# A change to a kernel

A Trainium2 kernel in raw Bass. Each change is traced through the code before it is run; then its result is given, and at the end why.

## The inputs

From the reference program:

~~~python
kernel_name = 'mk_gnn_ffn_d2_gnn_r16_f707b8'
~~~

The reference program's inputs, by name, type and shape:

~~~text
x: float32 [3125, 256]
src: int32 [100000]
dst: int32 [100000]
edge_attr_64: float32 [100000, 64]
L0_gnn_W1: float32 [320, 512]
L0_gnn_b1: float32 [512]
L0_gnn_W2: float32 [512, 256]
L0_gnn_b2: float32 [256]
L0_ffn_gate_w: float32 [256, 16]
L0_ffn_gate_b: float32 [16]
L0_ffn_w1: float32 [16, 256, 512]
L0_ffn_w2: float32 [16, 256, 512]
L0_ffn_w3: float32 [16, 512, 256]
L1_gnn_W: float32 [256, 256]
L1_gnn_b: float32 [256]
L1_ffn_attention_mask: float32 [8, 1, 1, 256]
L1_ffn_wr: float32 [256, 1]
L1_ffn_br: float32 [1]
L1_ffn_w1: float32 [256, 1024]
L1_ffn_b1: float32 [1024]
L1_ffn_w2: float32 [1024, 256]
L1_ffn_b2: float32 [256]
~~~

## The kernel

This version passes the check below. Parts that the changes do not touch are left out, as marked.

~~~python
from contextlib import ExitStack
import concourse.bass as bass
from concourse import mybir
ALU = mybir.AluOpType
ACT = mybir.ActivationFunctionType
AX = mybir.AxisListType
F32 = mybir.dt.float32
BF16 = mybir.dt.bfloat16
F16 = mybir.dt.float16
I32 = mybir.dt.int32
U32 = mybir.dt.uint32
N = 3125
NT = 25
D = 256
NE = 100000
E0 = 782
EL = NE - 127 * E0
EC = 784
CH = 782
SL = 1848
SLP = 1920
NSB = SLP // 128
NB8 = SL // 8
KT = 44
KR = 126
GE = 1024
NG = 98
NQ = NG + NT - 1
# ... lines 29 to 34 stand in the diff
NS = 64
SC = 1024
PADNODE = 4095
# ... lines 38 to 53 left out
HB = 28600
# ... lines 55 to 62 left out
PAIRS = [[p[i:i + 2] for i in range(0, len(p), 2)] for p in PASSES]
ALL_PAIRS = [pr for p in PAIRS for pr in p]
NP_ = len(ALL_PAIRS)
TBANK = [7] * 10 + [7, 0, 1]
# ... lines 67 to 73 stand in the diff
    def __call__(self, shape, dt=F32):
        n = 1
        for s in shape:
            n *= s
        words = n if dt not in (BF16, F16) else (n + 1) // 2
        assert self.at + words <= HB, (self.at, words)
        v = self.arena[:, self.at:self.at + words]
        self.at += words
        if dt in (BF16, F16):
            v = v.bitcast(dt)[:, 0:n]
        elif dt != F32:
            v = v.bitcast(dt)
        if len(shape) == 2:
            v = v.rearrange("p (a b) -> p a b", b=shape[1])
        elif len(shape) == 3:
            v = v.rearrange("p (a b c) -> p a b c", b=shape[1], c=shape[2])
        return v
class Lane:
    def __init__(self, e):
        self.e, self.got, self.n, self.at = e, {}, {}, None
    def wait_ge(self, sem, val):
        if val > self.got.get(sem.name, 0):
            self.e.wait_ge(sem, val)
            self.got[sem.name] = val
    def done(self, ins, sem):
        ins.then_inc(sem, 1)
        self.n[sem.name] = self.n.get(sem.name, 0) + 1
        self.at = (sem, self.n[sem.name])
        return self.at
    def hold(self):
        if self.at:
            self.wait_ge(*self.at)
def bc(ap, axis, n):
    v = ap.unsqueeze(axis)
    shape = list(v.shape)
    shape[axis] = n
    return v.broadcast_to(shape)
def row(v):
    return v.rearrange("(a n) -> a n", a=1)
# ... lines 113 to 124 left out
def program(nc, x, src, dst, attr, gW1, gb1, gW2, gb2, gate_w, gate_b, ew1, ew2, ew3,
            cW, cb, amask, wr, br, fw1, fb1, fw2, fb2, out):
    ctx = ExitStack()
    with ctx:
        def sb(name, shape, dt=F32):
            return ctx.enter_context(nc.sbuf_tensor(name, shape, dt))
# ... lines 131 to 134 left out
        PS = [ctx.enter_context(nc.psum_tensor(f"ps{i}", [128, 512], F32)) for i in range(8)]
        X = sb("X", [128, NT, D])
        XB = sb("XB", [128, NT, D])
        ident = sb("ident", [128, 128])
        iof = sb("iof", [128, 128])
        iop = sb("iop", [128, 1])
        tri = sb("tri", [128, 128])
        ones = sb("ones", [128, 128])
# ... lines 143 to 148 left out
        agg = wkb[:, 0:NT * 65].rearrange("p (t f) -> p t f", f=65)
# ... lines 150 to 175 left out
        iob4 = sb("iob4", [128, 128, 4], BF16)
# ... lines 177 to 182 left out
        notfirst = sb("notfirst", [128, NX, NT], BF16)
        upto = sb("upto", [128, 128], BF16)
        onesb = sb("onesb", [128, 128], BF16)
        io64f = sb("io64f", [128, NS])
        ones16 = sb("ones16", [128, 128], F16)
        padt = sb("padt", [1, 128], I32)
        gf = sb("gf", [128, 1], I32)
        gst = sb("gst", [128, 1])
        cf = sb("cf", [128, 7], I32)
        cst = sb("cst", [128, 7])
        ioc = sb("ioc", [128, 7])
        ioj = sb("ioj", [128, NSB])
# ... lines 195 to 202 stand in the diff
        late = sb("late", [128, NR])
        slo = sb("slo", [128, EC], BF16)
        shi = sb("shi", [128, EC], BF16)
        cn = sb("cn", [128, NT])
        ei = sb("ei", [128, NS], I32)
        newx = sb("newx", [128, NS], I32)
        tok_out = sb("tok_out", [128, NS], U32)
        arena = sb("arena", [128, HB])
        xt_d = nc.dram_tensor("xt_scr", [NT * 128, D], F32).ap()
        y2_d = nc.dram_tensor("y2_scr", [NT * 256, D], F32).ap()
        a_d = nc.dram_tensor("a_scr", [SL * 75 * 128], F16).ap()
        xh_d = nc.dram_tensor("xh_scr", [NT * 128, D], F32).ap()
        x3_d = nc.dram_tensor("x3_scr", [NT * 128, D], F32).ap()
        y_d = nc.dram_tensor("y_scr", [NT * 128, 512], F16).ap()
        dc_d = nc.dram_tensor("dc_scr", [CH * 128], I32).ap()
# ... lines 218 to 242 stand in the diff
        Df = Cut(arena, ca.at + GE)([GE])
        oh = ca([DB * 2, 128, 4], BF16)
        ringb = ring.bitcast(BF16).rearrange("p a (r f two) -> p a r f two", two=2, f=64)
        r1b = r1.bitcast(BF16).rearrange("p a (r f two) -> p a r f two", two=2, f=64)
        ringf = ring.rearrange("p a (r f) -> p a r f", f=64)
        r1f = r1.rearrange("p a (r f) -> p a r f", f=64)
# ... lines 249 to 270 stand in the diff
        mx = ca([NT, 8])
        mi = ca([NT, 8], U32)
        HT = ca([2, 4, 512])
        mlp_end = ca.at
        ca = Cut(arena, mlp_end)
        idb = ca([NT, 2], BF16)
        M = ca([NX, NT, 2], BF16)
# ... lines 278 to 280 left out
        end = ca([NX])
        base = ca([NX])
        slot = ca([NT * 2])
        cmp = ca([NS, NX])
# ... lines 285 to 290 left out
        ca = Cut(arena, weights_at)
# ... lines 292 to 296 left out
        ca = Cut(arena)
        xsb = ca([4, D])
        xT = ca([2, D])
        hs = ca([HID])
        hid = ca([2, HID])
# ... lines 302 to 316 left out
        ca = Cut(arena)
# ... lines 318 to 327 left out
        ca = Cut(arena)
# ... lines 329 to 339 left out
        one = ca([8])
# ... lines 341 to 357 left out
        ld_gf, ld_cf, ld_src, ld_w0, ld_w1, ld_f, ld_cw, ld_x = (
            sem("ld_" + n) for n in ("gf", "cf", "src", "w0", "w1", "f", "cw", "x"))
        st_dp, st_dc, st_zero, ld_D, ld_DS = (sem(n) for n in ("st_dp", "st_dc", "st_zero", "ld_D", "ld_DS"))
# ... lines 361 to 372 left out
        g_iota = sem("g_iota")
        (a_seg, a_cry, a_sum, a_sq, a_rs0, a_xh0, a_xt, a_ct, a_ht, a_rs1, a_xh1, a_xt1, a_exp, a_cols, a_deg, a_cw, a_xT, a_silu, a_adj,
         a_rs2, a_xn, a_yh, a_ct2, a_rs3, a_xh3, a_xt3, a_h3, a_scl) = (sem("a_" + n) for n in (
            "seg", "cry", "sum", "sq", "rs0", "xh0", "xt", "ct", "ht", "rs1", "xh1", "xt1", "exp", "cols", "deg", "cw", "xT", "silu", "adj",
            "rs2", "xn", "yh", "ct2", "rs3", "xh3", "xt3", "h3", "scl"))
        (v_own, v_once, v_pad, v_goff, v_cmp, v_drel, v_r1, v_oh, v_lo, v_agg, v_ohl, v_x1, v_ag1, v_nm1, v_lg, v_ex,
         v_hid, v_yb, v_onehot, v_c2, v_ag2, v_nm2, v_yl, v_ev, v_x3, v_ag3, v_nm3, v_res, v_cnt3,
         v_y) = (sem("v_" + n) for n in (
# ... lines 381 to 389 stand in the diff
            cut0 = (NG - 1) * GE
            e.wait_ge(v_pad, 1)
            eng.dma_start(gf[1:NG - 1, :], dst[GE:cut0].rearrange("(g c) -> g c", c=GE)[:, 0:1],
                          allow_slow_non_contiguous=True).then_inc(ld_gf, 16)
            eng.dma_start(gf[NG - 1:NG, :], row(dst[cut0:cut0 + 1])).then_inc(ld_gf, 16)
            eng.dma_start(dp_d[0:cut0].rearrange("(p c) -> p c", c=GE),
                          dst[0:cut0].rearrange("(p c) -> p c", c=GE)).then_inc(st_dp, 16)
            eng.dma_start(row(dp_d[cut0 + PADS:NG * GE]), row(dst[cut0:NE])).then_inc(st_dp, 16)
            e.wait_ge(g_iota, 1)
            eng.dma_start(row(dp_d[cut0:cut0 + PADS]), neg1[:, :]).then_inc(st_dp, 16)
            e.wait_ge(v_pad, 2)
            for k in range(6):
                eng.dma_start(cf[:, k:k + 1], dst[k * 16384:(k + 1) * 16384].rearrange("(p c) -> p c", c=128)[:, 0:1],
                              allow_slow_non_contiguous=True).then_inc(ld_cf, 16)
# ... lines 404 to 425 stand in the diff
            eng.dma_start(cWn, cW.rearrange("(k p) n -> p k n", p=128)).then_inc(ld_cw, 16)
            for g in GROUPS:
                a, b = g[0], g[-1] + 1
                e.wait_ge(a_xh1, b)
                eng.dma_start(xt_d[a * 128:b * 128, :].rearrange("(t p) d -> p t d", p=128), XB[:, a:b, :]).then_inc(st_xt, 16)
            def expert_weights(i):
                s, m = i % NW, lane_slot(i)
                e.wait_ge(v_once, V_EI)
                e.wait_ge(v_once, V_SLOT)
                e.wait_ge(p_h2, i - NW + 1)
                fresh = eng.value_load(newx[0:1, m:m + 1], min_val=0, max_val=1)
                with eng.If(fresh):
                    r = eng.value_load(ei[0:1, m:m + 1], min_val=0, max_val=NX - 1)
                    eng.dma_start(W1[:, s, :, :], ev1[:, bass.ds(r * 2, 2), :]).then_inc(ld_e1[s], 16)
                    r = eng.value_load(ei[0:1, m:m + 1], min_val=0, max_val=NX - 1)
                    eng.dma_start(W2[:, s, :, :], ev2[:, bass.ds(r * 2, 2), :]).then_inc(ld_e2[s], 16)
# ... lines 442 to 444 left out
                e.wait_ge(p_y, i - NW + 1)
                e.wait_ge(p_once, P_IDS)
                fresh = eng.value_load(newx[0:1, m:m + 1], min_val=0, max_val=1)
                with eng.If(fresh):
                    r = eng.value_load(ei[0:1, m:m + 1], min_val=0, max_val=NX - 1)
                    eng.dma_start(W3[:, s, :, :], ev3[:, bass.ds(r * 4, 4), :]).then_inc(ld_e3[s], 16)
# ... lines 451 to 459 left out
            def adjacency(n, k):
# ... lines 461 to 464 left out
                e.wait_ge(p_deg, NCS)
                if o + AB0 >= NAB:
                    e.wait_ge(p_adj, SL // 4)
# ... lines 468 to 488 left out
            def pairs_in(g):
# ... lines 490 to 493 left out
                e.wait_ge(p_y, NS)
                e.wait_ge(p_adj, SL // 4)
# ... lines 496 to 523 left out
        def pool_program(eng):
            e = Lane(eng)
            def iota(ap, pattern, sem_, base=0, cm=0):
# ... lines 527 to 555 stand in the diff
                                   bass.IndirectOffsetOnAxis(ap=gpi[0:NQ, 0:1], axis=0)).then_inc(ld_D, 16)
            e.wait_ge(v_once, V_IDX)
            e.wait_ge(st_dc, 96)
            for into, frm in ((Dg, dc_d), (Sg, sc_d)):
                for k in range(NSB):
                    e.wait_ge(p_seg, 3 * (k + NSB * (into is Sg)))
                    eng.indirect_dma_start(into[:, k, :], None, frm.rearrange("(i c) -> i c", c=128),
                                           bass.IndirectOffsetOnAxis(ap=cidx[:, k:k + 1], axis=0)).then_inc(ld_DS, 16)
            def tokens(i):
                m = lane_slot(i)
                e.wait_ge(v_once, V_IDS)
                e.wait_ge(st_xt, 16 * NGR)
                e.wait_ge(p_xT, i - 3)
                eng.indirect_dma_start(xsb[:, i % 4, :], None, xt_d,
                                       bass.IndirectOffsetOnAxis(ap=tok_in[:, m:m + 1], axis=0)).then_inc(ld_xs[i % 4], 16)
# ... lines 571 to 580 left out
            for k in range(KT):
# ... lines 582 to 584 left out
                for i in range(NEV):
                    e.wait_ge(st_A[i], 16 * len(range(i, (SL + 15) // 16, NEV)))
                eng.indirect_dma_start(yv[0:KR, k, :], None, y_d[0:y_rows(k), :],
                                       bass.IndirectOffsetOnAxis(ap=yidx[0:KR, k:k + 1], axis=0)).then_inc(ld_yv[k % NYV], 16)
            def results(g):
                a, b = g[0], g[-1] + 1
                e.wait_ge(v_res, b)
                eng.dma_start(xh_d[a * 128:b * 128, :].rearrange("(t p) d -> p t d", p=128), XB[:, a:b, :]).then_inc(st_x3, 16)
                eng.dma_start(x3_d[a * 128:b * 128, :].rearrange("(t p) d -> p t d", p=128), X[:, a:b, :]).then_inc(st_x3, 16)
                f = min(b, NT - 1)
                if a < f:
                    eng.dma_start(out[a * 128:f * 128, :].rearrange("(t p) d -> p t d", p=128), X[:, a:f, :]).then_inc(st_out, 16)
                if b == NT:
                    eng.dma_start(out[(NT - 1) * 128:N, :], X[0:N - (NT - 1) * 128, NT - 1, :]).then_inc(st_out, 16)
            for pr in ALL_PAIRS:
                results(pr)
            def pull(r, into, frm, sem_):
                e.wait_ge(v_once, V_GID)
                e.wait_ge(st_x3, 16 * 2 * NP_)
                e.wait_ge(p_k, KT * len(PASSES))
                eng.indirect_dma_start(into[:, r, :], None, frm,
                                       bass.IndirectOffsetOnAxis(ap=gid[:, r:r + 1], axis=0)).then_inc(sem_, 16)
# ... lines 607 to 611 left out
            for r in range(NR):
                e.wait_ge(v_y, r + 1)
                e.wait_ge(v_once, V_SID)
                e.wait_ge(st_out, 16 * (NP_ + 1))
                eng.indirect_dma_start(
                    out, bass.IndirectOffsetOnAxis(ap=sid[:, r:r + 1], axis=0), x3g[:, r, :], None,
# ... lines 618 to 624 stand in the diff
            eng.dma_start(w1a, gW1[0:64, :]).then_inc(ld_w0, 16)
            eng.dma_start(w1b, gW1[64:320, :].rearrange("(k p) n -> p k n", p=128)).then_inc(ld_w0, 16)
            eng.dma_start(w2g, gW2.rearrange("(k p) n -> p k n", p=128)).then_inc(ld_w0, 16)
            eng.dma_start(b1g[:, :], gb1.rearrange("(c p) -> p c", p=128), allow_slow_non_contiguous=True).then_inc(ld_w0, 16)
            eng.dma_start(b2g[:, :], row(gb2).broadcast_to([128, D])).then_inc(ld_w0, 16)
            eng.dma_start(gw[:, :, :], gate_w.rearrange("(k p) n -> p k n", p=128)).then_inc(ld_w0, 16)
            eng.dma_start(gb[:, :], row(gate_b).broadcast_to([128, NX])).then_inc(ld_w0, 16)
            eng.dma_start(cbr[:, :], row(cb).broadcast_to([128, D])).then_inc(ld_w1, 16)
            eng.dma_start(wrr[:, :], wr.rearrange("d o -> o d").broadcast_to([128, D])).then_inc(ld_w1, 16)
# ... lines 634 to 652 stand in the diff
                    eng.activation(XB[:, t, :], X[:, t, :], ACT.Identity, scale=1.0 / D,
                                   accum_out=mv[:, t, 0:1]).then_inc(a_sum, 1)
                if 44 <= m < 44 + NT:
                    t = m - 44
                    e.wait_ge(v_once, V_NM0)
# ... lines 658 to 660 left out
                if m == 44 + NT:
                    e.wait_ge(a_sq, NT)
                    eng.activation(rs[:, :], mv[:, :, 1], ACT.Sqrt, bias=epsc[:, 0:1], scale=1.0 / D).then_inc(a_rs0, 1)
                if 84 <= m < 84 + NT:
                    e.wait_ge(v_once, V_SHIFT0)
# ... lines 666 to 668 left out
            def turned(gi):
                if gi < NGR:
                    n = 128 * len(GROUPS[gi])
                    e.wait_ge(p_tp, gi + 1)
                    e.wait_ge(p_hid, 4 * (gi - 1))
                    e.wait_ge(v_agg, gi + 1)
                    eng.activation(CT[0:64, gi % 2, 0:n], PS[7][0:64, 0:n], ACT.Identity).then_inc(a_ct, 1)
            def gate_in(gi, c):
                if 0 <= gi < NGR:
                    n = 128 * len(GROUPS[gi])
                    e.wait_ge(p_gt, 2 * gi + c + 1)
                    if gi:
                        e.wait_ge(p_gm, GROUPS[gi][0])
                    eng.activation(XT1[:, c, 0:n], PS[c][:, 0:n], ACT.Identity).then_inc(a_xt1, 1)
            turned(0)
            for gi in range(NGR + 2):
                if gi < NGR:
                    n = 128 * len(GROUPS[gi])
                    for c in range(4):
                        e.wait_ge(p_hid, 4 * gi + c + 1)
                        if gi > 1:
                            e.wait_ge(p_out, GROUPS[gi - 2][-1] + 1)
# ... lines 691 to 709 left out
            e.wait_ge(p_out, NT)
            e.wait_ge(p_hid, 4 * NGR)
            eng.dma_start(f1, fw1.rearrange("(k p) n -> p k n", p=128)).then_inc(ld_f, 16)
            eng.dma_start(f2, fw2.rearrange("(k p) n -> p k n", p=128)).then_inc(ld_f, 16)
            for h in range(2):
                to = (CB, BB)[h]
                for q in range(4):
                    n = min(512, SLP - 512 * q)
                    e.wait_ge(p_cols, 4 * h + q + 1)
                    eng.activation(to[:, 512 * q:512 * q + n], PS[4 + q % 2][:, 0:n], ACT.Identity).then_inc(a_cols, 1)
            e.wait_ge(p_once, P_CW)
            eng.activation(cWT[:, :, :], PS[7][:, :].rearrange("p (a b) -> p a b", b=256), ACT.Identity).then_inc(a_cw, 1)
            def tokens_turned(i):
                e.wait_ge(p_xT, i + 1)
# ... lines 724 to 736 left out
            for i in range(NS):
# ... lines 738 to 740 left out
                e.wait_ge(p_h1, i + 1)
# ... lines 742 to 744 left out
            e.wait_ge(v_once, V_DEG)
            eng.activation(dinv[:, :], dinv[:, :], ACT.Sqrt).then_inc(a_deg, 1)
            for gi, g in enumerate(COMB):
# ... lines 748 to 752 left out
                for t in g:
                    normalize(t, a_xn)
                    e.wait_ge(a_xn, t + 1)
                    e.wait_ge(p_y, NS)
                    e.wait_ge(p_h2, NS)
                    eng.activation(yhl[:, t, 0:256], XB[:, t, :], ACT.Identity, scale=YS).then_inc(a_yh, 1)
            for q, pr in enumerate(ALL_PAIRS):
                a, b, n = pr[0], pr[-1] + 1, 128 * len(pr)
                for t in pr:
                    e.wait_ge(v_ev, t + 1)
                    eng.activation(XB[:, t, :], XB[:, t, :], ACT.Identity, scale=dinv[:, t:t + 1]).then_inc(a_scl, 1)
# ... lines 764 to 766 left out
                eng.activation(CT2[:, q % 2, :, 0:n], PS[TBANK[q]][:, :].rearrange("p (c n) -> p c n", c=2)[:, :, 0:n],
                               ACT.Identity).then_inc(a_ct2, 1)
# ... lines 769 to 774 left out
            def selected_turned(gi):
                n = 128 * len(GROUPS3[gi])
                for c in range(2):
                    e.wait_ge(p_xt3, 2 * gi + c + 1)
                    e.wait_ge(p_h3, 8 * (gi - 1))
                    e.wait_ge(p_k, KT * len(PASSES))
                    eng.activation(XT3[:, gi % 2, c, 0:n], PS[c][:, 0:n], ACT.Identity).then_inc(a_xt3, 1)
# ... lines 782 to 792 left out
        def vector_program(eng):
            e = Lane(eng)
            def own(ins):
                e.done(ins, v_own)
# ... lines 797 to 805 left out
                e.done(eng.scalar_tensor_tensor(nm[:, a:b], mv[:, a:b, 0], -1.0, rs[:, a:b], ALU.mult, ALU.mult), sem_)
            e.done(eng.memset(gf[:, :], 0), v_pad)
# ... lines 808 to 831 stand in the diff
            own(eng.tensor_copy(gpi[0:NQ, :], gq[0:NQ, :]))
            e.done(eng.scalar_tensor_tensor(hp128[0:NQ, :], iop[0:NQ, :], 1.0, gq[0:NQ, :], ALU.mult, ALU.subtract), v_once)
            own(eng.tensor_scalar(tmp, PS[7][:, 0:NQ], -1.0, None, ALU.add))
            e.hold()
            e.done(eng.tensor_scalar(goff, tmp, 128.0, float(LASTROW), ALU.mult, ALU.min), v_goff)
            own(eng.tensor_tensor(hq, ioq, tmp, ALU.subtract))
            e.hold()
# ... lines 839 to 844 stand in the diff
            e.hold()
            own(eng.tensor_scalar(cf[:, :], cf[:, :], 2731, None, ALU.mult))
            e.hold()
# ... lines 848 to 918 stand in the diff
                    rest_one(k + 2)
                e.wait_ge(p_seg, k - DB + 2)
                e.done(eng.tensor_tensor(oh[:, 2 * s:2 * s + 4, :, :], bc(iob4[:, :, :], 1, 4),
                                         bc(drel[:, k:k + 2, :].rearrange("p k (g r) -> p (k g) r", r=4), 2, 128),
# ... lines 923 to 926 left out
                if k == 40:
                    e.wait_ge(a_sum, NT)
                    e.hold()
                    e.done(eng.tensor_scalar(nm[:, :], mv[:, :, 0], -1.0, None, ALU.mult), v_once)
                if k == 80:
                    e.wait_ge(a_rs0, 1)
                    e.hold()
# ... lines 934 to 949 stand in the diff
                e.hold()
                e.done(eng.tensor_tensor(agg[:, a:b, 0:64], agg[:, a:b, 0:64], bc(cn[:, a:b], 2, 64), ALU.mult), v_agg)
            for gi in range(NGR + 2):
                if 0 < gi <= NGR:
# ... lines 954 to 958 left out
                    for t in g:
                        e.wait_ge(p_out, t + 1)
# ... lines 961 to 965 left out
                if 0 <= gi - 2 < NGR:
                    g = GROUPS[gi - 2]
                    e.wait_ge(p_gm, g[-1] + 1)
# ... lines 969 to 976 left out
                if gi == 3:
                    e.wait_ge(ld_DS, 16 * 2 * NSB)
# ... lines 979 to 991 left out
            e.wait_ge(p_once, P_POS)
# ... lines 993 to 1155 left out
            for n in range(len(PASSES)):
# ... lines 1157 to 1160 left out
                e.wait_ge(p_k, KT * (n + 1))
# ... lines 1162 to 1175 left out
            own(eng.tensor_scalar(jk[:, 1:2], padc[:, :], -3.0e38, None, ALU.mult))
            def pads_last(ap):
# ... lines 1178 to 1184 stand in the diff
            e.done(eng.tensor_scalar(vv, wm, 0.0, 0.0, ALU.is_ge, ALU.add, accum_out=cnt3[:, 0:1]), v_cnt3)
            e.wait_ge(p_tot, 1)
            own(eng.tensor_scalar(one[:, 2:3], PS[5][:, 0:1], float(KEEP), None, ALU.is_lt))
            e.hold()
            own(eng.tensor_scalar(one[:, 0:1], one[:, 2:3], -2.0, 1.0, ALU.mult, ALU.add))
            own(eng.tensor_scalar(one[:, 1:2], one[:, 2:3], float(N - 2 * KEEP + 1), float(KEEP), ALU.mult, ALU.add))
# ... lines 1191 to 1217 left out
            e.wait_ge(p_once, P_TWO)
# ... lines 1219 to 1249 left out
            e.wait_ge(p_once, P_RID)
# ... lines 1251 to 1272 left out
                    e.done(eng.scalar_tensor_tensor(x3g[:, r, :], yz[:, r % 2, :], wg[:, r:r + 1], x3g[:, r, :],
                                                    ALU.mult, ALU.add), v_y)
# ... lines 1275 to 1306 stand in the diff
                    e.wait_ge(v_r1, k + 1)
                    eng.matmul(z[:, 0:64], hot, r1b[:, s, r, :, 1], start=False, stop=False)
                    e.wait_ge(ld_ring[m % RA], 16 * (m // RA + 1))
                    ins = eng.matmul(z[:, 0:64], hot, ringb[:, m % RA, r, :, 1], start=False, stop=(m == 0 and r == 7))
                if m:
# ... lines 1312 to 1317 stand in the diff
                for j, t in enumerate(tiles):
                    ins = eng.transpose(PS[bank][0:parts, j * 128:(j + 1) * 128], src_of(t), ident[:, :])
# ... lines 1320 to 1332 left out
            for gi in range(NGR + 2):
                if gi < NGR:
                    n, s = 128 * len(GROUPS[gi]), gi % 2
                    for c in range(4):
                        z = PS[3 + c % 2]
                        e.wait_ge(a_ht, 4 * gi + c - 1)
                        e.wait_ge(a_xt, GROUPS[gi][-1] + 1)
# ... lines 1340 to 1343 left out
                        eng.matmul(z[:, 0:n], w1a[:, c * 128:(c + 1) * 128], CT[0:64, s, 0:n], start=False,
                                   stop=True).then_inc(p_hid, 1)
                        if c == 1:
                            turned(gi + 1)
                if 0 < gi <= NGR:
                    g, s = GROUPS[gi - 1], (gi - 1) % 2
                    for j, t in enumerate(g):
# ... lines 1351 to 1355 left out
                        ins.then_inc(p_out, 1)
# ... lines 1357 to 1363 left out
                if 0 <= gi - 2 < NGR:
                    g = GROUPS[gi - 2]
                    e.wait_ge(v_lg, gi - 2)
                    for j, t in enumerate(g):
# ... lines 1368 to 1371 left out
                        ins.then_inc(p_gm, 1)
            e.wait_ge(v_once, V_M)
# ... lines 1374 to 1376 left out
            ins.then_inc(p_once, 1)
            e.wait_ge(v_once, V_COLS)
# ... lines 1379 to 1585 left out
~~~

## The check

Each version is built for the chip and then run in the instruction-level simulator with its race detector on. The run must end, and the outputs must be finite and agree with the reference within bounds. A version can fail by a data race, a semaphore race, a deadlock, NaN or inf, wrong values, a read of memory that it has not written, or a refusal by the build. The simulator fills memory that was never written with NaN and refuses most reads of bytes that still belong to an earlier tile. The race detector takes semaphore waits and drains, with what follows from them, as order. Queue order serves between TensorE's matmuls and transposes, except in the row-tile case below; on another engine it does not order a compute instruction's write after an earlier compute instruction's read, whatever the distance. It also counts as data races, when nothing orders them, two engines on one PSUM bank and 32-partition quadrant, reads included; two matmuls from different row tiles of one tiling mode into one bank and quadrant; and two Pool instructions in which different Q7 cores both read or both write the same 16 partitions, the cores being counted from each operand's start partition. A wait on an engine's compute instruction covers its earlier compute instructions. Most reads of SBUF or PSUM bytes last written under another tensor's name are refused, padding included.

## Change 1, to the kernel above

~~~diff
--- before.py
+++ after.py
@@ -29,6 +29,7 @@
 LASTROW = (NE - GE) // 8
 PADS = NG * GE - NE
 RA = 8
+G_ALL = 23
 DB = 6
 NX = 16
 HID = 512
@@ -67,7 +68,7 @@
 OBANK = [3] * 5 + [6] * 5 + [6, 2, 7]
 (V_CST, V_STA, V_DF, V_IDX, V_NM0, V_SHIFT0, V_COLS, V_M, V_SLOT, V_SLOT1, V_SLOT2, V_EI, V_IDS, V_DEG, V_DINV, V_TWO, V_RID,
  V_GID, V_SID) = range(1, 20)
-P_STA, P_UB, P_POS, P_CW, P_IDS, P_TWO, P_RID = range(1, 8)
+P_STA, P_CNT, P_ROW, P_POS, P_CW, P_IDS, P_TWO, P_RID = range(1, 9)
 class Cut:
     def __init__(self, arena, at=0):
         self.arena, self.at = arena, at
@@ -195,8 +196,6 @@
         us1 = sb("us1", [128, NSB])
         n75 = sb("n75", [128, NSB])
         cidx = sb("cidx", [128, NSB], U32)
-        m42 = sb("m42", [128, 42])
-        rmod = sb("rmod", [128, 1])
         nod = sb("nod", [128, KT])
         yidx = sb("yidx", [128, KT], U32)
         tab = sb("tab", [128, 8, 15], I32)
@@ -218,25 +217,22 @@
         sc_d = nc.dram_tensor("sc_scr", [CH * 128], I32).ap()
         dp_d = nc.dram_tensor("dp_scr", [NG * GE], I32).ap()
         ca = Cut(arena)
-        azf = ca([512])
-        early = ca.at
+        azf = ca([D])
         srci, s1, s2 = (ca([EC], I32) for _ in range(3))
-        big = ca([NT, NQ])
-        store = Cut(arena, early)([NQ, 65])
-        ca = Cut(arena, early + NQ * 65)
+        flags = ca([7, SLP], F16)
         ioq = ca([NQ])
         cmpg = ca([NQ])
         gq = ca([1])
         gpi = ca([1], U32)
         hp128 = ca([1])
         hq = ca([NQ])
+        hqi = ca([NQ], I32)
         keep = ca([NQ])
         goff = ca([NQ], I32)
-        qlast = ca([NT], I32)
+        tmp = ca([NQ])
+        carry = ca([2, 65])
         r1 = ca([DB, 512])
         drel = ca([NQ, 8], BF16)
-        tmp = ca([NQ])
-        ioh = ca([NT])
         ring = ca([RA, 512])
         lo = ca([DB, 8, 65], BF16)
         Di = Cut(arena, ca.at)([GE], I32)
@@ -249,22 +245,17 @@
         Dr = Df[0:NQ, :].rearrange("q (p r) -> q r p", r=8)
         attr_v = attr.rearrange("(a r) f -> a (r f)", r=8)
         TOP = HB - 3 * SLP
-        io16j = Cut(arena, TOP - SLP // 2)([SLP], F16)
-        assert ca.at <= TOP - SLP // 2
+        assert ca.at <= TOP
+        io16j = Cut(arena, TOP)([SLP], F16)
         ca = Cut(arena, TOP)
         Hg = ca([NSB, 128], I32)
         Dg = ca([NSB, 128], I32)
         Sg = ca([NSB, 128], I32)
-        carry = Cut(arena, TOP - SLP // 2)([2, 65])
-        cmpc = Cut(arena, TOP)([2, SLP], F16)
-        prod = Cut(arena, TOP + SLP)([SLP])
-        ub = Cut(arena, TOP + 2 * SLP)([SLP])
         Cf = Dg.bitcast(F32)
         Bf = Sg.bitcast(F32)
         ca = Cut(arena, 10240)
         cWn = ca([2, D])
         weights_at = ca.at
-        assert early + NQ * 65 <= weights_at
         CT = ca([2, 512])
         XT1 = ca([2, 512])
         lg = ca([NT, NX])
@@ -381,9 +372,9 @@
             "own", "once", "pad", "goff", "cmp", "drel", "r1", "oh", "lo", "agg", "ohl", "x1", "ag1", "nm1", "lg", "ex",
             "hid", "yb", "onehot", "c2", "ag2", "nm2", "yl", "ev", "x3", "ag3", "nm3", "res", "cnt3",
             "y"))
-        (p_once, p_drel, p_seg, p_deg, p_xt, p_tp, p_hid, p_out, p_gt, p_gm, p_xT, p_h1, p_h2, p_y, p_cmp,
+        (p_once, p_drel, p_seg, p_deg, p_xt, p_tp, p_hid, p_out, p_gt, p_gm, p_xT, p_h1, p_h2, p_y,
          p_cols, p_adj, p_k, p_t3, p_conv, p_tot, p_xt3, p_h3, p_y3) = (sem("p_" + n) for n in (
-            "once", "drel", "seg", "deg", "xt", "tp", "hid", "out", "gt", "gm", "xT", "h1", "h2", "y", "cmp",
+            "once", "drel", "seg", "deg", "xt", "tp", "hid", "out", "gt", "gm", "xT", "h1", "h2", "y",
             "cols", "adj", "k", "t3", "conv", "tot", "xt3", "h3", "y3"))
         def sync_program(eng):
             e = Lane(eng)
@@ -404,22 +395,13 @@
             eng.dma_start(cf[0:13, 6:7], dst[6 * 16384:6 * 16384 + 13 * 128].rearrange("(p c) -> p c", c=128)[:, 0:1],
                           allow_slow_non_contiguous=True).then_inc(ld_cf, 16)
             eng.dma_start(cf[13:14, 6:7], row(dst[781 * 128:781 * 128 + 1])).then_inc(ld_cf, 16)
-            e.wait_ge(v_pad, 3)
-            eng.dma_start(srci[0:127, 0:E0], src[0:127 * E0].rearrange("(p c) -> p c", c=E0)).then_inc(ld_src, 16)
-            eng.dma_start(srci[127:128, 0:EL], src[127 * E0:NE].rearrange("(p c) -> p c", c=EL)).then_inc(ld_src, 16)
-            cut1 = (CH - 1) * 128
-            for d_, s_ in ((dc_d, dst), (sc_d, src)):
-                eng.dma_start(d_[0:cut1].rearrange("(p c) -> p c", c=1408),
-                              s_[0:cut1].rearrange("(p c) -> p c", c=1408)).then_inc(st_dc, 16)
-                eng.dma_start(row(d_[cut1:NE]), row(s_[cut1:NE])).then_inc(st_dc, 16)
-                e.wait_ge(g_iota, 3)
-                eng.dma_start(row(d_[NE:CH * 128]), padt[:, 0:CH * 128 - NE]).then_inc(st_dc, 16)
             e.wait_ge(v_goff, 1)
             for k in range(NQ):
                 e.wait_ge(p_seg, k - RA + 1)
                 r = eng.value_load(goff[0:1, k:k + 1], min_val=0, max_val=LASTROW)
                 eng.dma_start(ring[:, k % RA, :], attr_v[bass.ds(r, 128), :]).then_inc(ld_ring[k % RA], 16)
                 if k == 40:
+                    e.wait_ge(g_iota, G_ALL)
                     for j in range(2):
                         eng.dma_start(y2_d[j * NT * 128 + N:(j + 1) * NT * 128, :], azf[0:NT * 128 - N, 0:D]).then_inc(st_zero, 16)
             e.wait_ge(v_agg, NGR)
@@ -527,29 +509,28 @@
                 eng.iota(ap, pattern=pattern, base=base, channel_multiplier=cm,
                          allow_small_or_imprecise_dtypes=True).then_inc(sem_, 1)
             eng.memset(neg1[:, :], -1).then_inc(g_iota, 1)
-            eng.memset(azf, 0.0).then_inc(g_iota, 1)
-            eng.memset(padt[:, :], PADNODE).then_inc(g_iota, 1)
-            iota(iof[:, :], [[1, 128]], g_iota)
             iota(iop[:, :], [[0, 1]], g_iota, cm=1)
             iota(ioq, [[1, NQ]], g_iota)
-            iota(ioh, [[1, NT]], g_iota)
+            iota(iof[:, :], [[1, 128]], g_iota)
             iota(ioc[:, :], [[128, 7]], g_iota, cm=1)
+            iota(io16j, [[1, SLP]], g_iota)
+            eng.memset(padt[:, :], PADNODE).then_inc(g_iota, 1)
+            iota(iob4[:, :, :], [[1, 128], [0, 4]], g_iota)
             iota(ioj[:, :], [[128, NSB]], g_iota, cm=1)
-            iota(io16j, [[1, SLP]], g_iota)
-            iota(m42[:, :], [[-3, 42]], g_iota, cm=1)
+            iota(nod[:, :], [[KR, KT]], g_iota, base=3, cm=1)
+            eng.memset(azf, 0.0).then_inc(g_iota, 1)
             iota(io16[:, :], [[1, NX]], g_iota)
             iota(io25[:, :], [[128, NT]], g_iota)
             iota(iob25[:, :], [[1, NT]], g_iota)
-            iota(iob4[:, :, :], [[1, 128], [0, 4]], g_iota)
             iota(iob2[:, :, :], [[1, 128], [0, 2]], g_iota)
             iota(io64[:, :], [[128, NS]], g_iota)
             iota(iop1[:, :], [[0, 1]], g_iota, base=1, cm=1)
             iota(iotk[:, :, :], [[1, NT], [NT, 2]], g_iota)
-            eng.memset(notfirst[:, :, :], 1.0).then_inc(g_iota, 1)
-            e.wait_ge(g_iota, 20)
+            eng.memset(notfirst[:, :, 1:NT], 1.0).then_inc(g_iota, 1)
             eng.memset(notfirst[:, :, 0:1], 0.0).then_inc(g_iota, 1)
             iota(tab[:, 7, :], [[1, 15]], g_iota, base=1)
             iota(late[:, :], [[128, NR]], g_iota, cm=1)
+            eng.memset(onesb[:, :], 1.0).then_inc(g_iota, 1)
             e.wait_ge(v_once, V_STA)
             e.wait_ge(st_dp, 48)
             eng.indirect_dma_start(Di[0:NQ, :], None, dp_d.rearrange("(g c) -> g c", c=GE),
@@ -618,7 +599,14 @@
                     bounds_check=N - 1, oob_is_err=False).then_inc(st_fin, 16)
         def scalar_program(eng):
             e = Lane(eng)
-            e.wait_ge(ld_cf, 128)
+            e.wait_ge(v_goff, 1)
+            cut1 = (CH - 1) * 128
+            for d_, s_ in ((dc_d, dst), (sc_d, src)):
+                eng.dma_start(d_[0:cut1].rearrange("(p c) -> p c", c=1408),
+                              s_[0:cut1].rearrange("(p c) -> p c", c=1408)).then_inc(st_dc, 16)
+                eng.dma_start(row(d_[cut1:NE]), row(s_[cut1:NE])).then_inc(st_dc, 16)
+                e.wait_ge(g_iota, 7)
+                eng.dma_start(row(d_[NE:CH * 128]), padt[:, 0:CH * 128 - NE]).then_inc(st_dc, 16)
             eng.dma_start(X[:, 0:NT - 1, :], x[0:(NT - 1) * 128, :].rearrange("(t p) d -> p t d", p=128)).then_inc(ld_x, 16)
             e.wait_ge(v_pad, 4)
             eng.dma_start(X[0:N - (NT - 1) * 128, NT - 1, :], x[(NT - 1) * 128:N, :]).then_inc(ld_x, 16)
@@ -634,19 +622,25 @@
             eng.dma_start(brr[:, :], br.rearrange("(a n) -> a n", a=1).broadcast_to([128, 1])).then_inc(ld_w1, 16)
             eng.dma_start(fb1c[:, :], fb1.rearrange("(c p) -> p c", p=128), allow_slow_non_contiguous=True).then_inc(ld_w1, 16)
             eng.dma_start(fb2r[:, :], row(fb2).broadcast_to([128, D])).then_inc(ld_w1, 16)
+            e.wait_ge(v_pad, 3)
+            eng.dma_start(srci[0:127, 0:E0], src[0:127 * E0].rearrange("(p c) -> p c", c=E0)).then_inc(ld_src, 16)
+            eng.dma_start(srci[127:128, 0:EL], src[127 * E0:NE].rearrange("(p c) -> p c", c=EL)).then_inc(ld_src, 16)
             def normalize(t, sem_):
                 eng.activation(XB[:, t, :], X[:, t, :], ACT.Identity, bias=nm[:, t:t + 1],
                                scale=rs[:, t:t + 1]).then_inc(sem_, 1)
             def x_turned(t):
                 e.wait_ge(p_xt, t + 1)
-                eng.activation(XB[:, t, :], PS[4 + t % 2][:, 0:256], ACT.Identity).then_inc(a_xt, 1)
-            e.wait_ge(v_once, V_IDX)
+                eng.activation(XB[:, t, :], PS[7][:, 0:256], ACT.Identity).then_inc(a_xt, 1)
+            e.wait_ge(v_goff, 2)
             for m in range(NQ):
+                window = eng.value_load(hqi[0:1, m:m + 1], min_val=0, max_val=NT - 1)
                 e.wait_ge(p_seg, m + 1)
                 if m + 1 < NQ:
-                    eng.activation(carry[:, m % 2, :], PS[m % 4][:, 0:65], ACT.Identity,
+                    eng.activation(carry[:, m % 2, :], PS[4 + m % 3][:, 0:65], ACT.Identity,
                                    scale=keep[:, m + 1:m + 2]).then_inc(a_cry, 1)
-                eng.activation(store[:, m, :], PS[m % 4][:, 0:65], ACT.Identity).then_inc(a_seg, 1)
+                e.wait_ge(a_seg, m)
+                eng.activation(agg[:, bass.ds(window, 1), :].rearrange("p a b -> p (a b)"), PS[4 + m % 3][:, 0:65],
+                               ACT.Identity).then_inc(a_seg, 1)
                 if 8 <= m < 8 + NT:
                     t = m - 8
                     e.wait_ge(ld_x, 32)
@@ -808,24 +802,24 @@
             e.done(eng.memset(cf[:, :], PADNODE), v_pad)
             e.done(eng.memset(srci[:, EL:EC], PADNODE), v_pad)
             e.done(eng.memset(X[:, NT - 1, :], 0.0), v_pad)
+            own(eng.memset(ones[:, :], 1.0))
             own(eng.memset(ones16[:, :], 1.0))
-            own(eng.memset(ones[:, :], 1.0))
             own(eng.memset(epsc[:, :], LNEPS))
-            e.wait_ge(g_iota, 21)
+            e.wait_ge(g_iota, 3)
+            e.wait_ge(ld_gf, 32)
+            e.hold()
+            own(eng.memset(gf[0:1, :], 0))
+            e.hold()
+            own(eng.tensor_scalar(gf[:, :], gf[:, :], 7, None, ALU.logical_shift_right))
+            e.hold()
+            own(eng.tensor_tensor(gst[:, :], gf[:, :], iop[:, :], ALU.add))
+            e.hold()
+            e.done(eng.tensor_scalar(cmpg[0:NG, :], ioq[0:NG, :], gst[0:NG, 0:1], None, ALU.is_ge), v_cmp)
+            e.wait_ge(g_iota, 4)
             own(eng.tensor_scalar(ident[:, :], iof[:, :], iop[:, 0:1], None, ALU.is_equal))
             own(eng.tensor_scalar(tri[:, :], iof[:, :], iop[:, 0:1], None, ALU.is_gt))
-            own(eng.memset(onesb[:, :], 1.0))
             own(eng.tensor_scalar(upto[:, :], iof[:, :], iop[:, 0:1], -1.0, ALU.is_le, ALU.mult))
             e.done(eng.tensor_scalar(padc[:, :], iop[:, :], float(N - (NT - 1) * 128), None, ALU.is_ge), v_once)
-            e.wait_ge(ld_gf, 32)
-            e.hold()
-            own(eng.memset(gf[0:1, :], 0))
-            e.hold()
-            own(eng.tensor_scalar(gf[:, :], gf[:, :], 7, None, ALU.logical_shift_right))
-            e.hold()
-            own(eng.tensor_tensor(gst[:, :], gf[:, :], iop[:, :], ALU.add))
-            e.hold()
-            e.done(eng.tensor_scalar(cmpg[0:NG, :], ioq[0:NG, :], gst[0:NG, 0:1], None, ALU.is_ge), v_cmp)
             e.wait_ge(p_once, P_STA)
             own(eng.tensor_scalar(gq[0:NQ, :], PS[6][0:NQ, 0:1], -1.0, None, ALU.add))
             e.hold()
@@ -839,6 +833,7 @@
             own(eng.tensor_scalar(hp128[0:NQ, :], hp128[0:NQ, :], 128.0, None, ALU.mult))
             own(eng.tensor_tensor(keep[:, 1:NQ], hq[:, 1:NQ], hq[:, 0:NQ - 1], ALU.is_equal))
             own(eng.memset(keep[:, 0:1], 0.0))
+            e.done(eng.tensor_copy(hqi, hq), v_goff)
             e.wait_ge(ld_cf, 128)
             e.hold()
             own(eng.memset(cf[0:1, 0:1], 0))
@@ -848,71 +843,46 @@
             own(eng.tensor_scalar(cf[:, :], cf[:, :], 13, None, ALU.logical_shift_right))
             e.hold()
             own(eng.tensor_tensor(cst[:, :], cf[:, :], ioc[:, :], ALU.add))
+            e.wait_ge(g_iota, 6)
             e.hold()
             for k in range(7):
-                e.wait_ge(p_cmp, k - 1)
-                e.done(eng.tensor_scalar(cmpc[:, k % 2, :], io16j, cst[:, k:k + 1], None, ALU.is_ge), v_cmp)
-            own(eng.tensor_tensor(big, bc(ioh, 2, NQ), bc(hq, 1, NT), ALU.is_ge))
-            e.hold()
-            own(eng.tensor_reduce(tmp[:, 0:NT], big, AX.X, ALU.add))
-            e.hold()
-            own(eng.tensor_scalar(qlast, tmp[:, 0:NT], -1.0, None, ALU.add))
-            ql = e.at
+                e.done(eng.tensor_scalar(flags[:, k, :], io16j, cst[:, k:k + 1], None, ALU.is_ge), v_cmp)
             e.wait_ge(ld_D, 16)
             e.done(eng.tensor_scalar(Df[0:NQ, :], Di[0:NQ, :], hp128[0:NQ, 0:1], None, ALU.subtract), v_once)
-            e.wait_ge(p_once, P_UB)
-            for q in range(4):
-                own(eng.tensor_tensor(ub[:, 480 * q:480 * q + 480], io16j[:, 480 * q:480 * q + 480], PS[q][:, 0:480], ALU.subtract))
-            own(eng.tensor_scalar(nod[:, 0:42], m42[:, :], 0.0, None, ALU.is_ge))
-            e.hold()
-            own(eng.scalar_tensor_tensor(nod[:, 0:42], m42[:, :], 2.0, nod[:, 0:42], ALU.is_le, ALU.mult))
-            e.hold()
-            own(eng.tensor_tensor(prod[:, 0:42], nod[:, 0:42], m42[:, :], ALU.mult))
-            e.hold()
-            own(eng.tensor_reduce(rmod[:, :], prod[:, 0:42], AX.X, ALU.add))
-            own(eng.tensor_copy(m42[:, :], nod[:, 0:42]))
-            e.hold()
-            own(eng.tensor_tensor(prod[:, 0:SL].rearrange("p (k s) -> p k s", s=42), ub[:, 0:SL].rearrange("p (k s) -> p k s", s=42),
-                                  bc(m42[:, :], 1, KT), ALU.mult))
-            e.hold()
-            own(eng.tensor_reduce(nod[:, :], prod[:, 0:SL].rearrange("p (k s) -> p k s", s=42), AX.X, ALU.add))
-            e.hold()
-            own(eng.tensor_scalar(nod[:, :], nod[:, :], 3.0, rmod[:, 0:1], ALU.mult, ALU.add))
-            e.hold()
-            own(eng.tensor_scalar(nod[:, :], nod[:, :], 3.0, float(NT * 128 - 1), ALU.add, ALU.min))
-            e.hold()
-            own(eng.tensor_copy(yidx[:, :], nod[:, :]))
-            own(eng.tensor_tensor(prod.rearrange("p (k s) -> p k s", s=128), ub.rearrange("p (k s) -> p k s", s=128),
-                                  bc(ident[:, :], 1, NSB), ALU.mult))
-            e.hold()
-            own(eng.tensor_reduce(us1[:, :], prod.rearrange("p (k s) -> p k s", s=128), AX.X, ALU.add))
-            e.hold()
-            own(eng.tensor_scalar(n75[:, :], us1[:, :], -75.0, -75.0, ALU.mult, ALU.add))
-            own(eng.tensor_tensor(us1[:, :], ioj[:, :], us1[:, :], ALU.subtract))
-            e.hold()
-            e.done(eng.tensor_scalar(cidx[:, :], us1[:, :], -1.0, None, ALU.add), v_once)
-            for hf in range(2):
-                e.wait_ge(p_drel, hf + 1)
-                e.done(eng.tensor_copy(drel[:, :, 4 * hf:4 * hf + 4],
-                                       PS[4 + hf][:, 0:4 * NQ].rearrange("p (r q) -> p q r", q=NQ)), v_drel)
-            e.wait_ge(ld_src, 32)
-            own(eng.tensor_scalar(s1, srci, 7, None, ALU.logical_shift_right))
-            own(eng.tensor_scalar(s2, srci, 127, None, ALU.bitwise_and))
-            e.hold()
-            own(eng.tensor_copy(slo[:, :], s2))
-            own(eng.tensor_copy(shi[:, :], s1))
             for s in range(DB):
                 own(eng.memset(lo[:, s, :, 64:65], 1.0))
+            def columns_one():
+                e.wait_ge(p_once, P_CNT)
+                own(eng.tensor_tensor(us1[:, :], PS[0][:, 0:NSB], ioj[:, :], ALU.subtract))
+                e.hold()
+                own(eng.tensor_scalar(n75[:, :], us1[:, :], 75.0, -75.0, ALU.mult, ALU.add))
+                e.done(eng.tensor_scalar(cidx[:, :], PS[0][:, 0:NSB], -1.0, None, ALU.add), v_once)
+            def rows_of_y():
+                e.wait_ge(p_once, P_ROW)
+                own(eng.scalar_tensor_tensor(nod[0:KR, :], PS[1][0:KR, 0:KT], -3.0, nod[0:KR, :], ALU.mult, ALU.add))
+                e.hold()
+                own(eng.tensor_scalar(yidx[0:KR, :], nod[0:KR, :], float(NT * 128 - 1), None, ALU.min))
+            def sources():
+                e.wait_ge(ld_src, 32)
+                own(eng.tensor_scalar(s1, srci, 7, None, ALU.logical_shift_right))
+                own(eng.tensor_scalar(s2, srci, 127, None, ALU.bitwise_and))
+                e.hold()
+                own(eng.tensor_copy(slo[:, :], s2))
+                own(eng.tensor_copy(shi[:, :], s1))
             def rest_one(k):
                 s, a = k % DB, k % RA
                 e.wait_ge(ld_ring[k % RA], 16 * (k // RA + 1))
                 e.wait_ge(ld_ring[(k + 1) % RA], 16 * ((k + 1) // RA + 1))
                 e.wait_ge(p_seg, k - DB + 2)
-                e.wait_ge(v_drel, 2)
                 e.done(eng.tensor_tensor(r1f[:, s:s + 2, :, :], ringf[:, a:a + 2, :, :], ringb[:, a:a + 2, :, :, 1],
                                          ALU.subtract), v_r1)
             rest_one(0)
-            qv = {}
+            for hf in range(2):
+                e.wait_ge(p_drel, hf + 1)
+                e.done(eng.tensor_copy(drel[:, :, 4 * hf:4 * hf + 4],
+                                       PS[4 + hf][:, 0:4 * NQ].rearrange("p (r q) -> p q r", q=NQ)), v_drel)
+            e.wait_ge(g_iota, 8)
+            e.wait_ge(v_drel, 2)
             for k in range(0, NQ, 2):
                 s = k % DB
                 if k + 2 < NQ:
@@ -934,16 +904,15 @@
                     own(eng.reciprocal(rs[:, :], rs[:, :]))
                     e.hold()
                     e.done(eng.tensor_tensor(nm[:, :], nm[:, :], rs[:, :], ALU.mult), v_once)
-                if k % 4 == 0 and k // 4 < NT:
-                    h = k // 4
-                    e.wait_ge(*ql)
-                    qv[h] = eng.value_load(qlast[0:1, h:h + 1], min_val=0, max_val=NQ - 1)
+                if k == 12:
+                    columns_one()
+                if k == 24:
+                    sources()
+                if k == 36:
+                    rows_of_y()
             e.wait_ge(a_seg, NQ)
             for g in GROUPS:
                 a, b = g[0], g[-1] + 1
-                for h in g:
-                    own(eng.tensor_copy(agg[:, h, :], store[:, bass.ds(qv[h], 1), :].rearrange("p a b -> p (a b)")))
-                e.hold()
                 own(eng.tensor_scalar(cn[:, a:b], agg[:, a:b, 64], 1.0, None, ALU.max))
                 e.hold()
                 own(eng.reciprocal(cn[:, a:b], cn[:, a:b]))
@@ -1178,7 +1147,7 @@
                 e.hold()
                 own(eng.scalar_tensor_tensor(ap[:, NT - 1:NT], ap[:, NT - 1:NT], jk[:, 0:1], jk[:, 1:2], ALU.mult, ALU.add))
             pads_last(wm)
-            e.wait_ge(g_iota, 23)
+            e.wait_ge(g_iota, G_ALL)
             for r in range(7):
                 own(eng.tensor_scalar(tab[:, r, :], tab[:, 7, :], SHIFTS[r], None, ALU.logical_shift_left))
             e.hold()
@@ -1275,32 +1244,40 @@
         def tensor_program(eng):
             e = Lane(eng)
             e.wait_ge(v_cmp, 1)
-            e.wait_ge(v_once, V_CST)
             eng.matmul(PS[6][0:NQ, 0:1], cmpg[0:NG, :], ones[0:NG, 0:1], start=True, stop=True)
             eng.matmul(PS[7][:, 0:NQ], ones[0:NG, :], cmpg[0:NG, :], start=True, stop=True).then_inc(p_once, 1)
-            for k in range(7):
-                e.wait_ge(v_cmp, k + 2)
-                for q in range(4):
-                    ins = eng.matmul(PS[q][:, 0:480], ones16[:, :], cmpc[:, k % 2, 480 * q:480 * q + 480],
-                                     start=(k == 0), stop=(k == 6))
-                ins.then_inc(p_cmp if k < 6 else p_once, 1)
             e.wait_ge(v_once, V_DF)
             for hf in range(2):
                 for r in range(4):
                     ins = eng.transpose(PS[4 + hf][:, r * NQ:(r + 1) * NQ], Dr[:, 4 * hf + r, :], ident[0:NQ, 0:NQ])
                 ins.then_inc(p_drel, 1)
+            def chunks_of_slots(m):
+                if m < 8:
+                    for k in range(2 * m, min(2 * m + 2, NSB)):
+                        for r in range(7):
+                            e.wait_ge(v_cmp, r + 2)
+                            ins = eng.matmul(PS[0][:, k:k + 1], flags[:, r, 128 * k:128 * k + 128], ones16[:, 0:1],
+                                             start=(k == 0 and r == 0), stop=(r == 6))
+                    if m == 7:
+                        ins.then_inc(p_once, 1)
+                elif 2 * (m - 8) < KT:
+                    for k in (2 * m - 16, 2 * m - 15):
+                        for r in range(7):
+                            ins = eng.matmul(PS[1][0:KR, k:k + 1], bc(flags[:, r, 42 * k:42 * k + 42], 2, 3), ones16[:, 0:1],
+                                             start=(k == 0 and r == 0), stop=(r == 6))
+                    if k == KT - 1:
+                        ins.then_inc(p_once, 1)
             def x_turned(t):
                 e.wait_ge(a_xh0, t + 1)
-                e.wait_ge(a_xt, t - 1)
-                e.wait_ge(v_drel, 2)
-                eng.transpose(PS[4 + t % 2][:, 0:128], XB[:, t, 0:128], ident[:, :])
-                eng.transpose(PS[4 + t % 2][:, 128:256], XB[:, t, 128:256], ident[:, :]).then_inc(p_xt, 1)
-            e.wait_ge(v_once, V_IDX)
+                e.wait_ge(a_xt, t)
+                e.wait_ge(v_goff, 1)
+                eng.transpose(PS[7][:, 0:128], XB[:, t, 0:128], ident[:, :])
+                eng.transpose(PS[7][:, 128:256], XB[:, t, 128:256], ident[:, :]).then_inc(p_xt, 1)
             for m in range(NQ):
-                z, s, k = PS[m % 4], m % DB, m // 2
+                z, s, k = PS[4 + m % 3], m % DB, m // 2
                 e.wait_ge(v_lo, k + 1)
                 e.wait_ge(v_oh, k + 1)
-                e.wait_ge(a_seg, m - 3)
+                e.wait_ge(a_seg, m - 2)
                 for r in range(8):
                     hot = oh[:, 2 * s + r // 4, :, r % 4]
                     eng.matmul(z[:, 0:65], hot, lo[:, s, r, :], start=(r == 0), stop=False)
@@ -1312,6 +1289,7 @@
                     e.wait_ge(a_cry, m)
                     ins = eng.matmul(z[:, 0:65], ident[:, :], carry[:, (m - 1) % 2, :], start=False, stop=True)
                 ins.then_inc(p_seg, 1)
+                chunks_of_slots(m)
                 if XT_AT <= m < XT_AT + NT:
                     x_turned(m - XT_AT)
             def turn(bank, tiles, src_of, parts, sem_):
~~~

### Trace

1. The hunks in order.
 - Constants: `G_ALL = 23`; P_UB becomes P_CNT, P_ROW.
 - Buffers: m42, rmod, store, big, ioh, qlast, cmpc, prod, ub go; `flags`, `hqi` and an own slot for carry come, and tmp moves ahead of carry; azf shrinks to 256 words; io16j moves to TOP.
 - Semaphores: p_cmp goes.
 - Sync: the src and dc/sc copies leave; a G_ALL wait comes at k == 40.
 - Pool: iotas and memsets are reordered, nod and onesb added.
 - Scalar: takes over those copies, reads banks 4..6 and 7, writes agg at a loaded window.
 - Vector: one g_iota wait of 21 becomes 3, 4, 6, 8 and later G_ALL; flags, columns_one, rows_of_y, sources are new.
 - Tensor: chunks_of_slots into banks 0 and 1; segment banks 4 + m % 3; x turns in bank 7.

2. Space, in words. azf 256; srci, s1, s2 end at 2608; flags 7*1920/2 = 6720 ends at 9328. ioq 9450, cmpg 9572, gq, gpi, hp128 9575, hq 9697, hqi 9819, keep 9941, goff 10063, tmp 10185, carry 10315. r1 13387, drel 13875, ring 17971, lo 19531, oh 22603. TOP = 28600 - 5760 = 22840, so `assert ca.at <= TOP` holds with 237 words (948 bytes) spare. carry crosses 10240, where cWn starts; the cWn load follows sync's `e.wait_ge(v_agg, NGR)`, which follows a_seg at NQ and so the last carry read. Closed.

3. Pool count: neg1 1, iop 2, ioq 3, iof 4, ioc 5, io16j 6, padt 7, iob4 8, ioj 9, nod 10, azf 11, io16 12, io25 13, iob25 14, iob2 15, io64 16, iop1 17, iotk 18, notfirst 19 and 20, tab 21, late 22, onesb 23. G_ALL is exact. The two notfirst memsets are now disjoint, so dropping the wait between them is sound. Scalar's wait of 7 covers padt.

4. Vector's reads against its partial waits. After `e.wait_ge(g_iota, 3)` it reads iop and ioq: covered. After 4 it reads iof: covered. Next come gq, goff, hq, keep, hqi, then `e.wait_ge(ld_cf, 128)`, the cf arithmetic, and
 `own(eng.tensor_tensor(cst[:, :], cf[:, :], ioc[:, :], ALU.add))`
 with `e.wait_ge(g_iota, 6)` on the line after it. ioc is increment 5. Does anything else order Pool's iota of ioc before this read?
 - P_STA: its tensor matmuls wait only on v_cmp 1, which is vector's own. No Pool order past 3.
 - ld_gf and ld_cf: sync issues them behind v_pad and `e.wait_ge(g_iota, 1)`. That gives neg1 only.
 - `e.hold()` waits on vector's own increments.
 - The cf lines between are all printed and hold no g_iota wait.
 The highest Pool increment known here is 4. The read of ioc is unordered with its write on another engine. The old wait of 21 covered it; the new one arrives an instruction late. A later wait does not order an earlier read.

5. Values if ioc happens to be written: by time it probably is, since vector has passed DMA waits and a tensor round trip. So a stale or NaN read is unlikely in the run, but no wait orders it, which is what the race detector tests.

6. ioj (9) and nod (10): columns_one at k == 12 and rows_of_y at k == 36 come after a g_iota wait of 8 only. Vector has passed `e.wait_ge(ld_D, 16)`, a DMA which Pool issues after all 23. Whether that completion counts as covering Pool's earlier compute is a question: the Trainium skill says of Pool that successive instructions are no barrier between cores. This remains a second, weaker suspicion. From k = 41 the ring loads follow sync's G_ALL wait, so io16, io25 and onesb after the loop are covered.

7. Banks. Segment m uses 4 + m % 3, last used by m - 3, and `e.wait_ge(a_seg, m - 2)` releases exactly that; at m = 3 it waits for 1. The drel reads of banks 4 and 5 precede v_oh 1, as do gq in 6 and tmp in 7. Bank 0 gets chunks for m = 0..7 (k 0..14), bank 1 for m = 8..29 (k 0..43). Each has a single start, at the first matmul; on the chip later columns find their bits clear and overwrite, as the Trainium skill's PSUM page states. Vector reads bank 0 after p_once 2 and bank 1 after p_once 3.

8. Progress. Vector at k = 12 needs tensor m = 7, and at k = 36 needs m = 29; both rest on earlier v_oh values. Scalar's `e.wait_ge(v_goff, 1)` depends on nothing of scalar's. x_turned with a_xt at t, in one bank, needs scalar's call for t - 1 to come early enough; that call and XT_AT are left out, so this stays open without a finding.

9. Arithmetic. Old n75 = -75*(s - cnt) - 75; new us1 = cnt - s and n75 = 75*us1 - 75: equal. cidx = cnt - 1 in both. yidx: 3 + 126k + p - 3*cnt[42k + p//3] equals the old 3*ub + p%3 + 3. agg: hq rises by 0 or 1, so the last write into each window is its full sum, and `e.wait_ge(a_seg, m)` orders repeated writes. v_once still gives V_IDX 4 before V_NM0 5.

10. Operands. The stationary `bc(flags[...], 2, 3)` has 42*3 = 126 columns for 126 output partitions, the repeat being a free-dimension step of 0. The flags are F16 with F16 ones. No printed rule refuses it.

11. Weighing: the ioc read is missing its order on every schedule and comes early in the vector stream, ahead of the ioj and nod question. Values and space trace clean. The forecast is a data race on ioc between Pool's iota and vector's add that makes cst.

Verdict before the run: it fails with a data race (chance of passing: 6 in 100).

### Result

The version was refused by the build.

~~~text
AssertionError: matmul: the stationary operand (lhsT) lowers to [[57200, 128], [1, 42], [0, 3]], which must be a [K, M] pattern with exactly one free dimension (got 3 dims including the partition dim); slice or rearrange lhsT so its free dims merge (the compiler back end: "RHS AP can only have one free dimension")
  line 1561, in kernel: program(nc, *args)
  line 1543, in program: block.tensor(tensor_program)
  line 1292, in tensor_program: chunks_of_slots(m)
  line 1266, in chunks_of_slots: ins = eng.matmul(PS[1][0:KR, k:k + 1], bc(flags[:, r, 42 * k:42 * k + 42], 2, 3), ones16[:, 0:1],
~~~

## Why change 1 failed

Another version passed the same check. Against the failing version (the hunks that bear on the fault; 4 others are left out):

~~~diff
--- before.py
+++ after.py
@@ -197,6 +197,8 @@
         n75 = sb("n75", [128, NSB])
         cidx = sb("cidx", [128, NSB], U32)
         nod = sb("nod", [128, KT])
+        spread = sb("spread", [128, KR])
+        cnt42 = sb("cnt42", [128, KT])
         yidx = sb("yidx", [128, KT], U32)
         tab = sb("tab", [128, 8, 15], I32)
         late = sb("late", [128, NR])
@@ -518,6 +521,7 @@
             iota(iob4[:, :, :], [[1, 128], [0, 4]], g_iota)
             iota(ioj[:, :], [[128, NSB]], g_iota, cm=1)
             iota(nod[:, :], [[KR, KT]], g_iota, base=3, cm=1)
+            iota(spread[:, :], [[1, KR]], g_iota, cm=-3)
             eng.memset(azf, 0.0).then_inc(g_iota, 1)
             iota(io16[:, :], [[1, NX]], g_iota)
             iota(io25[:, :], [[128, NT]], g_iota)
@@ -842,8 +846,8 @@
             e.hold()
             own(eng.tensor_scalar(cf[:, :], cf[:, :], 13, None, ALU.logical_shift_right))
             e.hold()
+            e.wait_ge(g_iota, 6)
             own(eng.tensor_tensor(cst[:, :], cf[:, :], ioc[:, :], ALU.add))
-            e.wait_ge(g_iota, 6)
             e.hold()
             for k in range(7):
                 e.done(eng.tensor_scalar(flags[:, k, :], io16j, cst[:, k:k + 1], None, ALU.is_ge), v_cmp)
@@ -852,14 +856,21 @@
             for s in range(DB):
                 own(eng.memset(lo[:, s, :, 64:65], 1.0))
             def columns_one():
+                e.wait_ge(g_iota, G_ALL)
                 e.wait_ge(p_once, P_CNT)
                 own(eng.tensor_tensor(us1[:, :], PS[0][:, 0:NSB], ioj[:, :], ALU.subtract))
                 e.hold()
                 own(eng.tensor_scalar(n75[:, :], us1[:, :], 75.0, -75.0, ALU.mult, ALU.add))
                 e.done(eng.tensor_scalar(cidx[:, :], PS[0][:, 0:NSB], -1.0, None, ALU.add), v_once)
+            def counts_of_three():
+                own(eng.tensor_scalar(sp2, spread[:, :], 0.0, None, ALU.is_ge))
+                e.hold()
+                own(eng.scalar_tensor_tensor(spread[:, :], spread[:, :], 2.0, sp2, ALU.is_le, ALU.mult))
+                e.wait_ge(p_once, P_CNT3)
+                e.done(eng.tensor_copy(cnt42[0:42, :], PS[1][0:42, 0:KT]), v_once)
             def rows_of_y():
                 e.wait_ge(p_once, P_ROW)
-                own(eng.scalar_tensor_tensor(nod[0:KR, :], PS[1][0:KR, 0:KT], -3.0, nod[0:KR, :], ALU.mult, ALU.add))
+                own(eng.scalar_tensor_tensor(nod[0:KR, :], PS[2][0:KR, 0:KT], -3.0, nod[0:KR, :], ALU.mult, ALU.add))
                 e.hold()
                 own(eng.tensor_scalar(yidx[0:KR, :], nod[0:KR, :], float(NT * 128 - 1), None, ALU.min))
             def sources():
@@ -1257,16 +1270,19 @@
                         for r in range(7):
                             e.wait_ge(v_cmp, r + 2)
                             ins = eng.matmul(PS[0][:, k:k + 1], flags[:, r, 128 * k:128 * k + 128], ones16[:, 0:1],
-                                             start=(k == 0 and r == 0), stop=(r == 6))
+                                             start=(k == 0 and r == 0), stop=(k == NSB - 1 and r == 6))
                     if m == 7:
                         ins.then_inc(p_once, 1)
                 elif 2 * (m - 8) < KT:
                     for k in (2 * m - 16, 2 * m - 15):
                         for r in range(7):
-                            ins = eng.matmul(PS[1][0:KR, k:k + 1], bc(flags[:, r, 42 * k:42 * k + 42], 2, 3), ones16[:, 0:1],
-                                             start=(k == 0 and r == 0), stop=(r == 6))
+                            ins = eng.matmul(PS[1][0:42, k:k + 1], flags[:, r, 42 * k:42 * k + 42], ones16[:, 0:1],
+                                             start=(k == 0 and r == 0), stop=(k == KT - 1 and r == 6))
                     if k == KT - 1:
                         ins.then_inc(p_once, 1)
+                elif m == 38:
+                    e.wait_ge(v_once, V_CNT3)
+                    eng.matmul(PS[2][0:KR, 0:KT], spread[0:42, :], cnt42[0:42, :], start=True, stop=True).then_inc(p_once, 1)
             def x_turned(t):
                 e.wait_ge(a_xh0, t + 1)
                 e.wait_ge(a_xt, t)
~~~

The cause is the stationary operand that the new `chunks_of_slots` passes, `bc(flags[:, r, 42 * k:42 * k + 42], 2, 3)`. The slice has one free dimension, 42 elements at step 1. `bc` adds an inner axis of count 3 at step 0, so the pattern has partitions plus two free dimensions, as the message prints: `[[57200, 128], [1, 42], [0, 3]]`. The 57200 is the arena row, 28600 words read as F16.

The two free dimensions merge only if the outer step equals 3 times the inner step; 1 is not 3 × 0. The product 42 × 3 = 126 suits the output `PS[1][0:KR, k:k + 1]`, but the shape does not decide. The deciding rule comes from the message: lhsT must be a [K, M] pattern with exactly one free dimension. The assertion falls while `tensor_program` is traced, before any ordering is examined.

The repair cures it. It multiplies the plain slice `flags[:, r, 42 * k:42 * k + 42]` into 42 partitions, copies the counts to `cnt42`, and repeats them with a second matmul. `spread` starts as `iota(spread[:, :], [[1, KR]], g_iota, cm=-3)`, the value j − 3p, and becomes 1 where that lies in 0..2. So output row j takes count j // 3, in `PS[2]`.

On a chip. The build refuses this version, so no program exists and nothing reaches a chip.

The trace in hindsight. Step 10 went wrong. It saw "a free-dimension step of 0" and closed with "No printed rule refuses it", treating the product 126 as proof that the operand is legal. The printed `bc` calls `unsqueeze` and `broadcast_to`, so writing out [step, count] pairs would have shown two free dimensions that do not merge. Every other stationary operand that the change prints has one, such as `oh[:, 2 * s + r // 4, :, r % 4]`, a single run at step 4.

Step 4's race on `ioc` stays plausible but not run, since the build stopped first. The passing version does not have it: `e.wait_ge(g_iota, 6)` now stands before the add. It also leaves step 6's question without effect, though unanswered, with `e.wait_ge(g_iota, G_ALL)` in `columns_one`. Step 4 made a small slip: sync issues both `gf` loads before its `e.wait_ge(g_iota, 1)`; only the `cf` loads come after it.

To carry over. When a change gives a matmul a broadcast or rearranged stationary operand, write its [step, count] pairs out and check that the free dimensions merge into one; a matching column total is not enough.
